# A change to a kernel

A Trainium2 kernel in raw Bass. Each change is traced through the code before it is run; then its result is given, and at the end why.

## The inputs

From the reference program:

~~~python
kernel_name = 'mk_hybrid_d1_jaxref_r4_ea9ce1'
~~~

The reference program's inputs, by name, type and shape:

~~~text
L0_attn_a_x: float32 [4, 1024, 512]
L0_attn_a_in_proj_w: float32 [2192, 512]
L0_attn_a_conv_w: float32 [1152, 4]
L0_attn_a_conv_b: float32 [1152]
L0_attn_a_dt_bias: float32 [16]
L0_attn_a_A_log: float32 [16]
L0_attn_a_D: float32 [16]
L0_attn_a_norm_w: float32 [1024]
L0_attn_a_out_proj_w: float32 [512, 1024]
L0_attn_b_in_proj_w: float32 [512, 2368]
L0_attn_b_conv_w: float32 [1280, 4]
L0_attn_b_conv_b: float32 [1280]
L0_attn_b_A_log: float32 [64]
L0_attn_b_D: float32 [64]
L0_attn_b_dt_bias: float32 [64]
L0_attn_b_norm_w: float32 [1024]
L0_attn_b_out_proj_w: float32 [1024, 512]
L0_ffn_in_gamma: float32 [512]
L0_ffn_in_beta: float32 [512]
L0_ffn_agg_w: float32 [512, 512]
L0_ffn_agg_b: float32 [512]
L0_ffn_pn_gamma: float32 [512]
L0_ffn_pn_beta: float32 [512]
L0_ffn_d1_w: float32 [512, 2048]
L0_ffn_d1_b: float32 [2048]
L0_ffn_d2_w: float32 [2048, 512]
L0_ffn_d2_b: float32 [512]
L0_ffn_bc_w: float32 [512, 512]
L0_ffn_bc_b: float32 [512]
L0_ffn_gate_w: float32 [512, 512]
L0_ffn_gate_b: float32 [512]
L0_ffn_out_gamma: float32 [512]
L0_ffn_out_beta: float32 [512]
~~~

## The kernel

This version passes the check below. Parts that the changes do not touch are left out, as marked.

~~~python
from contextlib import ExitStack
import concourse.bass as bass
from concourse import mybir
F32 = mybir.dt.float32
F32R = mybir.dt.float32r
BF16 = mybir.dt.bfloat16
ALU = mybir.AluOpType
ACT = mybir.ActivationFunctionType
P = 128
DM = 512
KD = DM // P
E = 1024
KE = E // P
BATCH, SEQ = 4, 1024
TOK = BATCH * SEQ
# ... lines 16 to 18 left out
TAPS = 4
# ... lines 20 to 40 left out
class Mixer:
    def __init__(self, tag, heads, head_dim, state, eps, gate_scale, conv_scale, gate_first):
        self.tag, self.H, self.HP, self.N = tag, heads, head_dim, state
        self.eps, self.gate_scale, self.conv_scale, self.gate_first = eps, gate_scale, conv_scale, gate_first
# ... lines 45 to 48 left out
        self.blocks = [(E + b * P, P) for b in range(KE + 2 * state // P)]
        self.dt_col = 2 * E + 2 * state
# ... lines 51 to 60 left out
def build_constants(nc, ctx, ffn):
# ... lines 62 to 85 left out
    with nc.Block() as block:
        @block.scalar
        def _(act):
            with nc.allow_non_contiguous_dma(reason="small vectors"):
                for name, dst in c["ffn"].items():
                    if name != "d1_b":
                        act.dma_start(dst[:], ffn[name].rearrange("(k p) -> p k", p=P)).then_inc(c["ffn_loaded"], 16)
# ... lines 93 to 97 left out
        def _(pool):
            k = [0]
            def step(ins):
                ins.then_inc(made, 1)
# ... lines 102 to 128 left out
        def _(dve):
# ... lines 130 to 142 left out
def mixer_phase(nc, cfg, c, mem, psum, x_src, x_dst, w):
    H, HP, N, NS = cfg.H, cfg.HP, cfg.N, cfg.slots
    NB = len(cfg.blocks)
    NSET, R = cfg.sets, cfg.rows
    FOLD = 2 * N == P
    PADDED = HP < 32
# ... lines 149 to 154 left out
    with ctx:
        def sb(name, shape, dt=F32):
            return ctx.enter_context(nc.sbuf_tensor(f"{cfg.tag}_{name}", shape, dt))
        signals = []
        def sig(name):
            signals.append(ctx.enter_context(nc.semaphore(f"{cfg.tag}_{name}")))
            return signals[-1]
        w_in = sb("w_in", [P, KD, cfg.proj])
        w_out = sb("w_out", [P, KE, DM])
        conv_w = sb("conv_w", [P, NB, TAPS])
        conv_b = sb("conv_b", [P, NB])
        norm_w = sb("norm_w", [P, KE])
        dt_bias = sb("dt_bias", [P, H])
        a_log = sb("a_log", [P, H])
        a_low, a_high = sb("a_low", [P, H]), sb("a_high", [P, H])
        d_skip = sb("d_skip", [P, H])
        x_in = sb("x_in", [P, 2, DM])
# ... lines 172 to 179 left out
        xs = sb("xs", [P, KE, SUP])
        bcs = sb("bcs", [P, 2, SUP])
        z_raw = sb("z_raw", [P, KE, SUP])
        zs = sb("zs", [P, KE, SUP])
        raw, sp_e = sb("raw", [P, 2, H]), sb("sp_e", [P, 2, H])
        dt = sb("dt", [P, 2, H])
        a_step = sb("a_step", [P, 2, H])
        aa = sb("aa", [P, 2, NS, 4, 8])
        xt = sb("xt", [P, 2, E])
        bt = sb("bt", [P, 2, N])
        xdt = sb("xdt", [P, 2, H // 2, 48]) if PADDED else sb("xdt", [P, 2, H, HP])
        cs3 = sb("cs3", [P, 3, 2, H])
        e3 = sb("e3", [P, 3, 2, H])
# ... lines 193 to 196 left out
        y1 = sb("y1", [P, E])
        skip = sb("skip", [P, E])
        xw = sb("xw", [P, E])
        state = sb("state", [P, E // 2]) if FOLD else sb("state", [P, E])
        e_fold = sb("e_fold", [P, 2, H // 2]) if FOLD else None
        yz = sb("yz", [P, KE, P])
        sq = sb("sq", [P, KE, P])
        rs = sb("rs", [P, P])
        rv, rr, rt = sb("rv", [P, 1]), sb("rr", [P, 1]), sb("rt", [P, 1])
# ... lines 206 to 212 stand in the diff
        res_loaded = [sig("res_loaded0"), sig("res_loaded1")]
        stored = [sig("stored0"), sig("stored1")]
        v_chain = sig("v_chain")
        a_chain = sig("a_chain")
        var_ready = sig("var_ready")
        r0_ready = sig("r0_ready")
        xn_ready = sig("xn_ready")
        work_full = sig("work_full")
# ... lines 221 to 263 left out
        blocks = [f"blk{b}" for b in range(NB)]
        fill0, fill1 = spread(["dt"] + blocks, NS), spread(["z1", "z2"], NS)
        b_and_g = ["BG"] if FOLD else ["BT", "GT"]
        def state_steps(j):
            return [f"state{j}"] if FOLD else [f"state{j}a", f"state{j}b"]
# ... lines 269 to 297 left out
        pro_steps = ["xnT0", "xnT1", "dt"] + blocks + ["z0", "z1", "z2", "sums", "small0"]
# ... lines 299 to 311 left out
        FIRST = len(pro_steps)
        LOOP = FIRST + len(first_uses)
        LAST = LOOP + (NSUP - 2) * len(loop_uses)
        def prologue():
            return Section(pro_steps, 0, 0, None, 0, 1, None)
        def first():
            return Section(first_uses, FIRST, FIRST % 2, 0, 1, 2, (pro_steps[-2:], None, 0))
# ... lines 319 to 330 left out
        def freed(eng, name, i, n):
# ... lines 332 to 358 left out
            elif name[:5] == "state":
# ... lines 360 to 363 left out
                eng.wait_ge(rv_ready, FREE + i * 2 + (name == "rt0"))
            elif name in ("out0", "pout"):
                eng.wait_ge(out_done, FREE + i * 2 + (name == "out0"))
            else:
                raise ValueError(name)
        with nc.Block() as block:
            @block.sync
            def _(sp):
# ... lines 372 to 391 stand in the diff
                def load_res(i, j):
                    sp.wait_ge(stored[j], STORED + 16 * i)
                    sp.dma_start(x_res[:, j, :], tile_src[2 * i + j]).then_inc(res_loaded[j], 16)
                def store(i, j):
                    sp.wait_ge(out_done, FREE + 2 * i + j + 1)
                    sp.dma_start(tile_dst[2 * i + j], x_res[:, j, :]).then_inc(stored[j], 16)
                def step(i, m, prev, nxt):
                    if m is not None:
                        load_x(m)
# ... lines 401 to 406 left out
                load_x(1)
                load_res(0, 0)
                step(0, 2, None, 1)
                with sp.Fori(0, NSUP - 3) as r:
# ... lines 411 to 414 left out
                for s in stored:
                    sp.wait_ge(s, STORED + 16 * NSUP)
            @block.tensor
            def _(pe):
                def project(dst, col, m):
                    for k in range(KD):
                        mm = nc.tensor.matmul(dst, w_in[:, k, col:col + m], xnT[:, k, :],
# ... lines 422 to 428 left out
                def use(name, sec):
# ... lines 430 to 442 left out
                    elif name == "dt":
                        pe.wait_ge(xnT_ready, FREE + 2 * n + 2)
                        for j in range(2):
                            for k in range(KD):
                                mm = nc.tensor.matmul(bank[:, j * H:(j + 1) * H], xnT[:, k, j * P:(j + 1) * P],
                                                      w_in[:, k, cfg.dt_col:cfg.dt_col + H],
                                                      start=(k == 0), stop=(k == KD - 1))
                    elif name[:3] == "blk":
                        col, m = cfg.blocks[int(name[3:])]
                        mm = project(bank[0:m, 0:SUP], col, m)
# ... lines 453 to 469 left out
                    elif name == "sums":
                        pe.wait_ge(aa_ready, n + 1)
                        for k, tri in enumerate((tri_le, tri_gt, ones)):
                            mm = nc.tensor.matmul(bank[:, k * 2 * H:(k + 1) * 2 * H], tri[:],
# ... lines 474 to 478 left out
                    elif name[:5] == "small":
# ... lines 480 to 486 left out
                    elif name[:4] == "yoff":
                        j, q = int(name[4]), "ab".index(name[5])
                        pe.wait_ge(state_ready, FREE + 2 * (2 * i + j))
                        if FOLD:
                            c_half = bcs[N:P, 0, j * P:(j + 1) * P] if q else bcs[0:N, 1, j * P:(j + 1) * P]
                            mm = nc.tensor.matmul(bank[:, :], c_half, state[q * N:(q + 1) * N, :], start=True, stop=True)
                        else:
                            mm = nc.tensor.matmul(bank[:, :], bcs[0:N, 1, j * P:(j + 1) * P],
                                                  state[0:N, q * 512:(q + 1) * 512], start=True, stop=True)
                    elif name[:5] == "state":
# ... lines 497 to 506 left out
                    elif name in ("rs0", "prs"):
                        pe.wait_ge(sq_done, FREE + 2 * (2 * i + (name == "rs0")))
                        for b in range(KE):
# ... lines 510 to 515 left out
                    else:
                        pe.wait_ge(yz_done, FREE + 2 * (2 * i + (name == "out0")))
                        for k in range(KE):
                            mm = nc.tensor.matmul(bank[:, :], yz[:, k, :], w_out[:, k, :],
                                                  start=(k == 0), stop=(k == KE - 1))
# ... lines 521 to 537 left out
                def ydiag_slot(tile, j, s):
                    pe.wait_ge(m_ready, FREE + tile * NS + s + 1)
                    if PADDED:
                        for odd in range(2):
                            for q in range(4):
                                mm = nc.tensor.matmul(ybank[32 * q:32 * q + 32, s * P:(s + 1) * P],
                                                      xdt[:, j, 4 * s + q, 16 * odd:16 * odd + 32],
                                                      decay[:, slot_buffer(j, s), 2 * q + odd, :],
                                                      start=False, stop=True, skip_group_check=True)
                    else:
                        for b in range(4):
                            for q in range(2):
                                mm = nc.tensor.matmul(ybank[64 * q:64 * q + 64, (4 * s + b) * P:(4 * s + b + 1) * P],
                                                      xdt[:, j, 8 * s + 2 * b + q, :],
# ... lines 552 to 554 left out
                def ident_add(tile):
                    pe.wait_ge(y1x_ready, FREE + tile + 1)
                    pe.wait_ge(yz_done, FREE + 2 * tile)
                    if not cfg.gate_first:
                        pe.wait_ge(sq_done, FREE + 2 * tile)
                    for b in range(KE):
# ... lines 561 to 564 left out
                def run(sec, steps):
                    for name in steps:
                        if is_use(name):
                            use(name, sec)
                        elif name[:5] == "ident":
                            ident_add(2 * sec.i + int(name[5]))
                        else:
                            kind, s = name.split(".")
                            j = int(kind[-1])
                            if kind[:3] == "seg":
                                seg_pair(2 * sec.i + j, int(s))
                            else:
                                if s == "0":
# ... lines 578 to 586 stand in the diff
                run(last_but_one(), schedule(True, True))
                run(last(), schedule(True, False))
                run(epilogue(), epi_steps)
            @block.scalar
            def _(act):
                steps = Steps()
                def link(ins):
                    ins.then_inc(a_chain, 1)
                    act.wait_ge(a_chain, steps.next())
                def norm_rsqrt(m):
                    act.wait_ge(var_ready, m + 1)
                    link(nc.scalar.activation(ln_r[:], ln_v[:], ACT.Ln))
                    nc.scalar.activation(ln_r[:], ln_r[:], ACT.Exp, scale=-0.5).then_inc(r0_ready, 1)
# ... lines 600 to 608 left out
                def block_copy(sec, b):
                    m = cfg.blocks[b][1]
# ... lines 611 to 615 left out
                    nc.scalar.activation(cv[0:m, b, :], bank[0:m, 0:SUP], ACT.Identity, bias=conv_b[0:m, b:b + 1],
                                         scale=conv_w[0:m, b, TAPS - 1:TAPS]).then_inc(tap_ready, 1)
# ... lines 618 to 622 left out
                def silus(sec):
# ... lines 624 to 626 left out
                    nc.scalar.activation(xs[:], cv[:, 0:KE, :], ACT.Silu).then_inc(silu_done, 1)
                    act.wait_ge(y1_ready, FREE + 4 * n)
                    if FOLD:
                        nc.scalar.activation(bcs[:, 0, :], cv[:, KE, :], ACT.Silu)
                        nc.scalar.activation(bcs[0:N, 1, :], cv[N:P, KE, :], ACT.Silu).then_inc(silu_done, 1)
                    else:
                        nc.scalar.activation(bcs[:], cv[:, KE:NB, :], ACT.Silu).then_inc(silu_done, 1)
                def gate_silu(i):
                    act.wait_ge(yz_done, FREE + 4 * i)
                    nc.scalar.activation(zs[:], z_raw[:], ACT.Silu, scale=cfg.gate_scale
# ... lines 637 to 662 left out
                def square(tile):
                    for half in range(2):
# ... lines 665 to 668 left out
                        src = yz[:, cols, :] if cfg.gate_first else \
                            ybank[:, half * 512:(half + 1) * 512].rearrange("p (b t) -> p b t", b=4)
                        nc.scalar.activation(sq[:, cols, :], src, ACT.Square).then_inc(sq_done, 1)
# ... lines 672 to 684 left out
                def supertile(sec, prev, nxt):
# ... lines 686 to 714 left out
                    for p in range(NP):
# ... lines 716 to 718 left out
                            slot_exp(sec, 1, 2 * p + 2)
                            slot_exp(sec, 1, 2 * p + 3)
                        if p == 0 and sec.ln is not None:
                            norm_rsqrt(sec.ln)
                        if nxt:
                            fills(sec, fill1[2 * p + 1])
                    if nxt:
                        sums_exp(sec.n)
# ... lines 727 to 740 stand in the diff
                for b in range(NB):
                    block_copy(sec, b)
                for k in range(3):
                    z_copy(sec, f"z{k}")
                norm_rsqrt(1)
                sums_exp(0)
                silus(sec)
                supertile(first(), False, True)
# ... lines 749 to 760 left out
            def _(dve):
                steps = Steps()
                def link(ins):
                    ins.then_inc(v_chain, 1)
                    dve.wait_ge(v_chain, steps.next())
                def norm_stats(n):
                    dve.wait_ge(x_loaded, 16 * n + 16)
                    nc.vector.bn_stats(stats[:, 0, :], x_in[:, 0, :])
                    link(nc.vector.bn_stats(stats[:, 1, :], x_in[:, 1, :]))
                    nc.vector.memset(carrier[:], 0.0)
                    nc.vector.bn_aggr(mv[:, 0, :], stats[:, 0, :])
                    link(nc.vector.bn_aggr(mv[:, 1, :], stats[:, 1, :]))
                    nc.vector.tensor_scalar(ln_v[:], mv[:, :, 1], LN_EPS, None, ALU.add).then_inc(var_ready, 1)
                def norm_apply(n):
                    dve.wait_ge(r0_ready, n + 1)
                    newton_rsqrt(dve, nc, link, ln_r[:], ln_v[:], ln_t[:])
                    dve.wait_ge(xnT_ready, FREE + 2 * n)
                    for j in range(2):
                        nc.vector.tensor_scalar(xn[:, j, :], x_in[:, j, :], mv[:, j, 0:1], ln_r[:, j:j + 1],
                                                ALU.subtract, ALU.mult).then_inc(xn_ready, 1)
                def dt_raw(sec):
                    dve.wait_ge(work_full, sec.full("dt"))
                    nc.vector.tensor_tensor(raw[:], sec.bank("dt")[:, 0:2 * H].rearrange("p (j h) -> p j h", j=2),
                                            dt_bias[:].unsqueeze(1).to_broadcast([P, 2, H]), ALU.add
# ... lines 785 to 788 left out
                def dt_finish(sec):
# ... lines 790 to 792 left out
                    link(nc.vector.tensor_tensor(a_step[:], dt[:], a_low[:].unsqueeze(1).to_broadcast([P, 2, H]),
                                                 ALU.mult))
                    link(nc.vector.tensor_scalar(a_step[:], a_step[:], -1.0, FLOOR, ALU.mult, ALU.max))
                    link(nc.vector.tensor_tensor(a_step[:], a_step[:], a_high[:].unsqueeze(1).to_broadcast([P, 2, H]),
                                                 ALU.mult))
                def conv_blocks(sec, group):
                    dve.wait_ge(tap_ready, FREE + sec.n * NB + group[-1] + 1)
                    for t in range(HALO):
                        for b in group:
                            m = cfg.blocks[b][1]
                            ins = nc.vector.scalar_tensor_tensor(
                                out=cv[0:m, b, :], in0=pre[0:m, b, t:t + SUP], scalar=conv_w[0:m, b, t:t + 1],
                                in1=cv[0:m, b, :], op0=ALU.mult, op1=ALU.add)
                            if t == HALO - 1:
                                ins.then_inc(conv_done, 1)
                            else:
                                ins.then_inc(v_chain, 1)
# ... lines 810 to 823 left out
                def next_decays(sec):
                    n = sec.n
                    dve.wait_ge(hilo_ready, FREE + 2 * n)
                    steps4 = a_step[:].rearrange("p j (g e) -> p (j g) e", e=8).unsqueeze(2).to_broadcast(
# ... lines 828 to 832 left out
                def make_xdt(sec, j):
# ... lines 834 to 838 left out
                    if PADDED:
                        xt4 = xt[:, j, :].rearrange("p (h o q) -> p h o q", o=2, q=HP)
                        dt4 = dt[:, j, :].rearrange("p (h o) -> p h o", o=2)
                        for odd in range(2):
                            ins = nc.vector.tensor_tensor(xdt[:, j, :, 32 * odd:32 * odd + HP], xt4[:, :, odd, :],
                                                          dt4[:, :, odd:odd + 1].to_broadcast([P, H // 2, HP]),
                                                          ALU.mult)
                        ins.then_inc(xdt_done, 1)
                    else:
                        nc.vector.tensor_tensor(xdt[:, j], xt[:, j, :].rearrange("p (h q) -> p h q", h=H),
                                                dt[:, j, :].unsqueeze(2).to_broadcast([P, H, HP]), ALU.mult
                                                ).then_inc(xdt_done, 1)
                def sums(sec):
                    dve.wait_ge(work_full, sec.full("sums"))
                    dve.wait_ge(e3_ready, FREE + sec.n)
                    nc.vector.tensor_copy(cs3[:].rearrange("p a j h -> p (a j h)"), sec.bank("sums")[:, 0:6 * H]
                                          ).then_inc(cs3_ready, 1)
                def masked_gt(sec):
# ... lines 857 to 860 left out
                    nc.vector.tensor_tensor(gt[:], sec.bank(b_and_g[-1])[:, GCOL:GCOL + 2 * P].rearrange("p (j l) -> p j l", j=2),
                                            tri_le[:].unsqueeze(1).to_broadcast([P, 2, P]), ALU.mult
                                            ).then_inc(gt_ready, 1)
                def small_sums(sec, j):
                    dve.wait_ge(work_full, sec.full(f"small{j}"))
                    sums_of = sec.bank(f"small{j}")[0:R, 0:NSET * P]
# ... lines 867 to 871 left out
                def exponent_sides(tile):
# ... lines 873 to 880 left out
                    nc.vector.tensor_tensor(c["rhs"][0][0:R], l_side[0:R, 0].unsqueeze(1).to_broadcast([R, 8, P]),
                                            c["of_head"][0:R].unsqueeze(2).to_broadcast([R, 8, P]), ALU.mult
                                            ).then_inc(rhs_ready[0], 1)
                def from_state(sec, j):
                    tile = 2 * sec.i + j
                    for q in range(2):
# ... lines 887 to 893 left out
                        hh = H // 2
                        nc.vector.tensor_tensor(y1[:, q * 512:(q + 1) * 512].rearrange("p (h q) -> p h q", h=hh),
                                                sec.bank(name)[:, :].rearrange("p (h q) -> p h q", h=hh),
                                                e3[:, 0, j, q * hh:(q + 1) * hh].unsqueeze(2).to_broadcast([P, hh, HP]),
                                                ALU.mult).then_inc(y1_ready, 1)
                def slot_mult(sec, j, s):
# ... lines 900 to 904 left out
                    nc.vector.tensor_tensor(d, d, gt[:, j].unsqueeze(1).to_broadcast([P, 8, P]), ALU.mult
                                            ).then_inc(m_ready, 1)
                def state_add(sec, j):
                    tile = 2 * sec.i + j
                    dve.wait_ge(dec_done, FREE + tile + 1)
                    if FOLD:
                        dve.wait_ge(work_full, sec.full(f"state{j}"))
                        nc.vector.tensor_tensor(state[:], state[:], sec.bank(f"state{j}")[:, :], ALU.add
                                                ).then_inc(state_ready, 2)
                        return
                    for q in range(2):
                        name = f"state{j}" + "ab"[q]
                        dve.wait_ge(work_full, sec.full(name))
                        half = state[0:N, q * 512:(q + 1) * 512]
# ... lines 919 to 933 left out
                def rms_var(sec, name):
                    dve.wait_ge(work_full, sec.full(name))
                    nc.vector.tensor_scalar(rv[:], sec.bank(name)[:, 0:1], 1.0 / E, cfg.eps, ALU.mult, ALU.add
# ... lines 937 to 946 left out
                def supertile(sec, prev, nxt):
# ... lines 948 to 992 left out
                    for p in range(NP):
# ... lines 994 to 996 left out
                        if p == 0 and sec.ln is not None:
                            norm_stats(sec.ln)
                        if p == min(1, NP - 1) and sec.ln is not None:
                            norm_apply(sec.ln)
                    if nxt:
                        sums(sec)
                        small_sums(sec, 0)
                    state_add(sec, 1)
                    gate(sec, 1)
                    if nxt:
                        exponent_sides(2 * sec.n)
# ... lines 1008 to 1033 stand in the diff
                    conv_blocks(sec, list(range(b, min(b + 2, NB))))
                next_decays(sec)
                keep_column(sec)
                halo(sec)
                norm_stats(1)
                norm_apply(1)
# ... lines 1040 to 1045 stand in the diff
                with dve.Fori(0, NSUP - 3) as r:
                    steps.section(r * per + base)
                    supertile(body(r), True, True)
                    assert steps.n == per, (steps.n, per)
                steps.section((NSUP - 3) * per + base)
                supertile(last_but_one(), True, True)
                supertile(last(), True, False)
                sec = epilogue()
                square_sums(sec, "prs")
# ... lines 1055 to 1058 left out
            def _(pool):
                def second_rhs(tile):
                    pool.wait_ge(l_side_ready, tile + 1)
                    nc.gpsimd.tensor_tensor(c["rhs"][1][:], l_side[:, 1].unsqueeze(1).to_broadcast([P, 8, P]),
                                            c["of_head"][:].unsqueeze(2).to_broadcast([P, 8, P]), ALU.mult
                                            ).then_inc(rhs_ready[1], 1)
                def tile_steps(i, j):
# ... lines 1066 to 1069 left out
                    if j == 0:
                        pool.wait_ge(kcol_ready, i + 1)
                        nc.gpsimd.tensor_tensor(e3[:, 0:3:2, 0, :], e3[:, 0:3:2, 0, :],
                                                kcol[:].unsqueeze(2).to_broadcast([P, 2, H]), ALU.mult
                                                ).then_inc(kept, 1)
                        pool.wait_ge(kept, FREE + i + 1)
                        if FOLD:
                            pool.wait_ge(dec_done, FREE + tile)
                            for q in range(2):
                                rows, heads = slice(q * N, (q + 1) * N), slice(q * H // 2, (q + 1) * H // 2)
                                one = ones[rows, 0:H].rearrange("p (j h) -> p j h", j=2)
                                ins = nc.gpsimd.tensor_tensor(e_fold[rows], e3[rows, 2, :, heads], one, ALU.mult)
                            ins.then_inc(folded, 1)
                            pool.wait_ge(folded, FREE + i + 1)
                    pool.wait_ge(xt_ready, FREE + 4 * i + 2 * j + 2)
                    nc.gpsimd.tensor_tensor(skip[:].rearrange("p (h q) -> p h q", h=H),
                                            xt[:, j, :].rearrange("p (h q) -> p h q", h=H),
                                            d_skip[:].unsqueeze(2).to_broadcast([P, H, HP]), ALU.mult
# ... lines 1088 to 1093 left out
                    if PADDED:
                        xw4 = xw[:].rearrange("p (h o q) -> p h o q", o=2, q=HP)
                        e4 = e3[:, 1, j, :].rearrange("p (h o) -> p h o", o=2)
                        for odd in range(2):
                            ins = nc.gpsimd.tensor_tensor(xw4[:, :, odd, :], xdt[:, j, :, 32 * odd:32 * odd + HP],
                                                          e4[:, :, odd:odd + 1].to_broadcast([P, H // 2, HP]), ALU.mult)
                        ins.then_inc(xw_ready, 1)
                    else:
                        nc.gpsimd.tensor_tensor(xw[:].rearrange("p (h q) -> p h q", h=H), xdt[:, j],
                                                e3[:, 1, j, :].unsqueeze(2).to_broadcast([P, H, HP]), ALU.mult
                                                ).then_inc(xw_ready, 1)
                    pool.wait_ge(xw_ready, FREE + tile + 1)
                    by_head = state[:].rearrange("p (h q) -> p h q", q=HP)
                    decays = e_fold[:, j, :] if FOLD else e3[:, 2, j, :]
                    nc.gpsimd.tensor_tensor(by_head, by_head,
                                            decays.unsqueeze(2).to_broadcast([P, H // 2 if FOLD else H, HP]), ALU.mult
# ... lines 1110 to 1116 stand in the diff
        clear_signals(nc, signals)
def ffn_phase(nc, tag, c, psum, x_src, x_dst, w):
    K_STEPS, HID = 4, 2048
    KH = HID // P
    COLS = 32
    NQ = P // COLS
    MB = KH // NQ
    NT = 4
    GT = NT * P
    GROUPS = TOK // GT
    AHEAD = 3
    RAW = 2
    PLACES = ("mean", "var", "d1", "hid", "d2", "col")
    PRODUCTS = [(1, 3, 2, 1, 2, 1), (0, 1, 1, 1, 2, 1), (0, 1, 1, 1, 2, 1), (1, 3, 2, 1, 2, 1)]
    TILES = {"mean": (0,), "var": (1, 2), "d1": (3,)}
    assert GROUPS == 2 * BATCH and AHEAD < K_STEPS and sum(map(sum, PRODUCTS)) == RAW * KD * KD
    EPS = 1e-6
    ident = c["ident"]
    src_t = x_src.rearrange("(g t p) d -> g p t d", p=P, t=NT)
    dst_t = x_dst.rearrange("(g t p) d -> g p t d", p=P, t=NT)
    ctx = ExitStack()
    with ctx:
        def sb(name, shape, dt=F32):
            return ctx.enter_context(nc.sbuf_tensor(f"{tag}_{name}", shape, dt))
        signals = []
        def sig(name):
            signals.append(ctx.enter_context(nc.semaphore(f"{tag}_{name}")))
            return signals[-1]
# ... lines 1145 to 1149 left out
        x_in, x_res0 = [sb(f"x_in{k}", [P, NT, DM]) for k in range(2)], sb("x_res", [P, NT, DM])
# ... lines 1151 to 1182 left out
        x_loaded = [sig("x_loaded0"), sig("x_loaded1")]
# ... lines 1184 to 1194 left out
        msg_ready = sig("msg_ready")
        stats_ready, shift_ready = sig("stats_ready"), sig("shift_ready")
        x1_ready, x1T_full, x1T_ready = sig("x1_ready"), sig("x1T_full"), sig("x1T_ready")
        gate_full, gate_taken, raw_ready = sig("gate_full"), sig("gate_taken"), sig("raw_ready")
        o_ready, o_full = sig("o_ready"), sig("o_full")
        stats2_ready, r_out_ready = sig("stats2_ready"), sig("r_out_ready")
        res_beta, tq_ready, done = sig("res_beta"), sig("tq_ready"), sig("done")
        with nc.Block() as block:
# ... lines 1203 to 1210 stand in the diff
                        sp.wait_ge(stored[n % 2], 16 * (n // 2))
                    elif n == 1:
                        sp.wait_ge(delta_full, K_STEPS + 2)
                    sp.dma_start(x_res[n % 2][:], src_t[n]).then_inc(res_loaded[n % 2], 16)
                def store(n):
                    sp.wait_ge(done, NT * (n + 1))
                    sp.dma_start(dst_t[n], x_res[n % 2][:]).then_inc(stored[n % 2], 16)
                sp.dma_start(last[:], x_src.rearrange("(b s) d -> b s d", b=BATCH)[:, SEQ - 1, :]
                             ).then_inc(last_loaded, 16)
                sp.dma_start(agg_w[:], w["agg_w"].rearrange("(k p) n -> p k n", p=P)).then_inc(w_agg, 16)
                load_x(0)
                sp.dma_start(d1_w[:], w["d1_w"].rearrange("(k p) n -> p k n", p=P)).then_inc(w_d1, 16)
                sp.dma_start(gate_w[:], w["gate_w"].rearrange("(k p) n -> p k n", p=P)).then_inc(w_gate, 16)
                sp.dma_start(d2_w[:], w["d2_w"].rearrange("(k p) n -> p k n", p=P)).then_inc(w_d2, 16)
                load_x(1)
                sp.dma_start(bc_w[:], w["bc_w"].rearrange("(k p) n -> p k n", p=P)).then_inc(w_bc, 16)
                for dst, name in ((gamma_row, "out_gamma"), (beta_row, "out_beta")):
# ... lines 1228 to 1243 stand in the diff
            def _(pe):
                def prepare(n, t):
                    pe.wait_ge(x1_ready, NT * n + t + 1)
                    if NT * n + t >= 2:
                        pe.wait_ge(x1T_ready, NT * n + t - 1)
                    for k in range(KD):
                        mm = nc.tensor.transpose(work[t % 2][:, k * P:(k + 1) * P], x1[:, t, k * P:(k + 1) * P],
                                                 ident[:])
                    mm.then_inc(x1T_full, 1)
# ... lines 1253 to 1263 left out
                def beside(step, place):
                    if 1 <= step < AHEAD:
                        for t in TILES.get(place, ()):
                            prepare(step, t)
                    for _ in range(PRODUCTS[step][PLACES.index(place)]):
# ... lines 1269 to 1283 left out
                def to_columns(count):
                    pe.wait_ge(delta_ready, count)
                    for m in range(KD):
                        mm = nc.tensor.matmul(col_ps[:, m * BATCH:(m + 1) * BATCH], delta_rows[:, m * P:(m + 1) * P],
                                              batch_of[:], start=True, stop=True)
                    mm.then_inc(col_full, 1)
                pe.wait_ge(rows_ready, 1)
                for k in range(KD):
# ... lines 1292 to 1299 stand in the diff
                to_columns(1)
                for step in range(K_STEPS):
                    pe.wait_ge(th_ready, step + 1)
                    for k in range(KD):
# ... lines 1304 to 1309 stand in the diff
                    for k in range(KD):
                        mm = nc.tensor.matmul(var_ps, c["mean_w"][:], sq[:, k, :], start=(k == 0), stop=(k == KD - 1))
                    mm.then_inc(var_full, 1)
                    beside(step, "var")
                    pe.wait_ge(t_ready, step + 2)
                    if step == 0:
                        pe.wait_ge(w_d1, 16)
                    for k in range(KD):
# ... lines 1318 to 1338 left out
                    beside(step, "col")
# ... lines 1340 to 1343 left out
                for n in range(GROUPS):
                    nx, ah = n + RAW, n + AHEAD
                    if nx < GROUPS:
                        logits(nx, 0)
                        logits(nx, 1)
                    for t in range(NT):
                        back(n, t)
                        if ah < GROUPS:
                            prepare(ah, t)
                    if nx < GROUPS:
                        logits(nx, 2)
                        logits(nx, 3)
            @block.scalar
            def _(act):
                def norm(n, t):
                    if t == 0:
                        act.wait_ge(shift_ready, n + 1)
                        if n >= 1:
# ... lines 1362 to 1367 stand in the diff
                        act.wait_ge(o_full, NT)
                    nc.scalar.copy(x1T[n][:, :, t * P:(t + 1) * P], work[t % 2][:, :].rearrange("p (k q) -> p k q", k=KD)
                                   ).then_inc(x1T_ready, 1)
                def sigmoid(n, m):
                    act.wait_ge(gate_full, KD * n + m + 1)
                    if m == 0 and n == GROUPS - 1:
                        act.wait_ge(o_full, NT)
                    nc.scalar.activation(gate[n][:, m, :], ybank[:, (m % 2) * 512:(m % 2 + 1) * 512], ACT.Sigmoid,
# ... lines 1376 to 1407 left out
                for n in range(GROUPS):
                    nx, ah = n + RAW, n + AHEAD
                    if nx < GROUPS:
# ... lines 1411 to 1414 left out
                    if ah < GROUPS:
                        for t in range(NT):
                            x1T_copy(ah, t)
                    if nx < GROUPS:
                        sigmoid(nx, 2)
                        sigmoid(nx, 3)
                    if ah + 1 < GROUPS:
# ... lines 1422 to 1424 left out
            def _(dve):
                count = [0]
                def link(ins):
                    count[0] += 1
                    ins.then_inc(v_chain, 1)
                    dve.wait_ge(v_chain, count[0])
                def over_k(vec):
                    return vec[:].unsqueeze(1).to_broadcast([P, KD, BATCH])
                def over_b(vec, blocks=KD):
                    return vec[:].unsqueeze(2).to_broadcast([P, blocks, BATCH])
                def normalise_last(k, eps):
# ... lines 1436 to 1439 left out
                    ins = nc.vector.tensor_scalar(last[:], last[:], l_mv[:, 0:1], l_r[:], ALU.subtract, ALU.mult)
                    if k:
                        ins.then_inc(rows_ready, 1)
                    else:
                        link(ins)
                def statistics(n):
                    dve.wait_ge(x_loaded[n % 2], 16 * (n // 2 + 1))
                    for t in range(NT):
                        ins = nc.vector.bn_stats(stats[:, t, :], x_in[n % 2][:, t, :])
                    return ins
                def aggregate(n):
                    if n >= 1:
                        dve.wait_ge(shift_ready, n)
                    nc.vector.memset(carrier[:], 0.0)
                    for t in range(NT):
                        ins = nc.vector.bn_aggr(mv[:, t, :], stats[:, t, :])
                    ins.then_inc(stats_ready, 1)
# ... lines 1457 to 1464 left out
                def back_statistics(n):
                    for t in range(NT):
                        dve.wait_ge(o_full, NT * n + t + 1)
                        ins = nc.vector.bn_stats(stats2[:, t, :], o_ps[t])
                    link(ins)
                    nc.vector.memset(carrier[:], 0.0)
                    for t in range(NT):
                        ins = nc.vector.bn_aggr(mv2[:, t, :], stats2[:, t, :])
                    ins.then_inc(stats2_ready, 1)
# ... lines 1474 to 1483 left out
                    xr = x_res[n % 2][:, t, :]
                    nc.vector.scalar_tensor_tensor(out=xr, in0=tq[:, t, :], scalar=r_out[:, t:t + 1], in1=xr,
                                                   op0=ALU.mult, op1=ALU.add).then_inc(done, 1)
                t4 = tt[:, :, 0:BATCH]
                nc.vector.memset(tt[:], 0.0)
                nc.vector.memset(hid[:], 0.0)
                link(nc.vector.tensor_reduce(batch_of[:], ident[:].rearrange("p (q c) -> p c q", c=COLS)[:, 0:BATCH, :],
                                             mybir.AxisListType.X, ALU.add))
                dve.wait_ge(last_loaded, 16)
# ... lines 1493 to 1504 stand in the diff
                nc.vector.tensor_tensor(th[:], col3, over_b(agg_b), ALU.add).then_inc(th_ready, 1)
                for step in range(K_STEPS):
                    ahead = step + 1
                    dve.wait_ge(mean_full, step + 1)
                    dve.wait_ge(th_ready, step + 1)
                    link(nc.vector.scalar_tensor_tensor(out=cen[:], in0=mean_ps.unsqueeze(1).to_broadcast(
                        [P, KD, BATCH]), scalar=-1.0, in1=th[:], op0=ALU.mult, op1=ALU.add))
                    nc.vector.tensor_tensor(sq[:], cen[:], cen[:], ALU.mult).then_inc(sq_ready, 1)
# ... lines 1513 to 1518 left out
                    if ahead <= AHEAD:
                        counted = statistics(ahead)
                    dve.wait_ge(hid_rows_full, step + 1)
                    nc.vector.tensor_copy(hid_rows[:], hid_rows_ps).then_inc(hid_rows_ready, 1)
                    if ahead <= AHEAD:
                        link(counted)
# ... lines 1525 to 1528 left out
                    if ahead <= AHEAD:
                        aggregate(ahead)
# ... lines 1531 to 1543 left out
                for n in range(GROUPS):
# ... lines 1545 to 1552 left out
                    if ah < GROUPS:
                        link(statistics(ah))
                        aggregate(ah)
# ... lines 1556 to 1559 left out
                for t in range(NT):
                    centre(GROUPS - 1, t)
                for t in range(NT):
                    finish(GROUPS - 1, t)
            @block.gpsimd
            def _(pool):
                count = [0]
                def link(ins):
                    count[0] += 1
                    ins.then_inc(p_chain, 1)
                    pool.wait_ge(p_chain, count[0])
                def in_scale(n):
                    pool.wait_ge(stats_ready, n + 1)
                    if n >= 1:
                        pool.wait_ge(x1_ready, NT * n)
# ... lines 1575 to 1602 left out
                for n in range(GROUPS):
                    ah = n + AHEAD + 1
                    if ah < GROUPS:
                        in_scale(ah)
                    out_scale(n)
                    if n >= 1 and n + 1 < GROUPS:
# ... lines 1609 to 1611 left out
def build(nc, out, **a):
# ... lines 1613 to 1615 left out
    mixer_a = Mixer("a", heads=16, head_dim=64, state=64, eps=1e-6, gate_scale=1.0, conv_scale=1.0, gate_first=True)
    mixer_b = Mixer("b", heads=64, head_dim=16, state=128, eps=1e-5, gate_scale=0.25, conv_scale=0.5,
# ... lines 1618 to 1621 left out
    with ExitStack() as ctx:
# ... lines 1623 to 1629 left out
        for k, stage in enumerate(STAGES):
            src, dst = route[k], route[k + 1]
            if stage == "A":
                mixer_phase(nc, mixer_a, c, None, psum, src, dst, part("L0_attn_a_"))
            elif stage == "B":
                mixer_phase(nc, mixer_b, c, None, psum, src, dst, part("L0_attn_b_"))
            else:
                ffn_phase(nc, f"f{k}", c, psum, src, dst, part("L0_ffn_"))
# ... lines 1638 to 1657 left out
~~~

## The check

Each version is built for the chip and then run in the instruction-level simulator with its race detector on. The run must end, and the outputs must be finite and agree with the reference within bounds. A version can fail by a data race, a semaphore race, a deadlock, NaN or inf, wrong values, a read of memory that it has not written, or a refusal by the build. The simulator fills memory that was never written with NaN and refuses most reads of bytes that still belong to an earlier tile.

## Change 1, to the kernel above

~~~diff
--- before.py
+++ after.py
@@ -206,7 +206,9 @@
         kcol = sb("kcol", [P, 1])
         carrier = sb("carrier", [P, 1])
         work, seg, ybank = psum["work"], psum["seg"], psum["y"]
-        weights = sig("weights")
+        xbc_loaded, z_loaded, out_loaded = sig("xbc_loaded"), sig("z_loaded"), sig("out_loaded")
+        small_loaded = sig("small_loaded")
+        conv_scaled, w_out_ready = sig("conv_scaled"), sig("w_out_ready")
         setup_v = sig("setup_v")
         setup_a = sig("setup_a")
         x_loaded = sig("x_loaded")
@@ -372,20 +374,10 @@
                 for s in stored:
                     sp.sem_inc(s, STORED)
                 sp.dma_start(x_in[:], xs_src[0]).then_inc(x_loaded, 16)
-                n_w = [0]
-                def load(dst, src):
-                    sp.dma_start(dst, src).then_inc(weights, 16)
-                    n_w[0] += 16
-                load(w_in[:], w["in_proj"].rearrange("(t p) n -> p t n", p=P))
-                with nc.allow_non_contiguous_dma(reason="small vectors"):
-                    for b, (col, m) in enumerate(cfg.blocks):
-                        load(conv_w[0:m, b, :], w["conv_w"][col - E:col - E + m, :])
-                        load(conv_b[0:m, b:b + 1], w["conv_b"][col - E:col - E + m].rearrange("(p a) -> p a", a=1))
-                    load(norm_w[:], w["norm_w"].rearrange("(k p) -> p k", p=P))
-                for dst, name in ((dt_bias, "dt_bias"), (a_log, "A_log"), (d_skip, "D")):
-                    load(dst[:], w[name].rearrange("(a h) -> a h", a=1).to_broadcast([P, H]))
-                load(w_out[:], w["out_proj"].rearrange("(k p) n -> p k n", p=P))
-                cfg.weight_count = n_w[0]
+                w_cols = w["in_proj"].rearrange("(t p) n -> p t n", p=P)
+                sp.dma_start(w_in[:, :, E:], w_cols[:, :, E:]).then_inc(xbc_loaded, 16)
+                sp.dma_start(w_in[:, :, 0:E], w_cols[:, :, 0:E]).then_inc(z_loaded, 16)
+                sp.dma_start(w_out[:], w["out_proj"].rearrange("(k p) n -> p k n", p=P)).then_inc(out_loaded, 16)
                 def load_x(m):
                     sp.wait_ge(xn_ready, FREE + 2 * m)
                     sp.dma_start(x_in[:], xs_src[m]).then_inc(x_loaded, 16)
@@ -578,9 +570,11 @@
                                     pe.wait_ge(xdt_done, FREE + 2 * sec.i + j + 1)
                                 ydiag_slot(2 * sec.i + j, j, int(s))
                 pe.sem_inc(ydiag_done, FREE + 2)
-                pe.wait_ge(weights, cfg.weight_count)
-                pe.wait_ge(setup_v, 3)
-                run(prologue(), pro_steps)
+                pe.wait_ge(xbc_loaded, 16)
+                run(prologue(), pro_steps[:-5])
+                pe.wait_ge(z_loaded, 16)
+                run(prologue(), pro_steps[-5:])
+                pe.wait_ge(w_out_ready, 1)
                 run(first(), schedule(False, True))
                 with pe.Fori(0, NSUP - 3) as r:
                     run(body(r), schedule(True, True))
@@ -727,14 +721,20 @@
                         silus(sec)
                 for s in (xnT_ready, tap_ready, z_ready, silu_done, xt_ready, bt_ready, exp_done, sq_done, e3_ready):
                     act.sem_inc(s, FREE)
+                with nc.allow_non_contiguous_dma(reason="small vectors"):
+                    for dst, name in ((dt_bias, "dt_bias"), (a_log, "A_log"), (d_skip, "D")):
+                        act.dma_start(dst[:], w[name].rearrange("(a h) -> a h", a=1).to_broadcast([P, H])
+                                      ).then_inc(small_loaded, 16)
+                    act.dma_start(conv_w[:], w["conv_w"].rearrange("(b p) t -> p b t", p=P)).then_inc(small_loaded, 16)
+                    act.dma_start(conv_b[:], w["conv_b"].rearrange("(b p) -> p b", p=P)).then_inc(small_loaded, 16)
+                    act.dma_start(norm_w[:], w["norm_w"].rearrange("(k p) -> p k", p=P)).then_inc(small_loaded, 16)
                 nc.scalar.preload_act_table_set(EXP_LN_TABLE)
-                act.wait_ge(weights, cfg.weight_count)
+                sec = prologue()
+                norm_rsqrt(0)
                 act.wait_ge(setup_v, 1)
                 nc.scalar.activation(a_low[:], a_low[:], ACT.Exp)
                 nc.scalar.activation(a_high[:], a_high[:], ACT.Exp).then_inc(setup_a, 1)
-                act.wait_ge(setup_v, 3)
-                sec = prologue()
-                norm_rsqrt(0)
+                act.wait_ge(conv_scaled, 1)
                 xnT_copy(sec, 0)
                 xnT_copy(sec, 1)
                 softplus(sec)
@@ -1008,26 +1008,24 @@
                 for s in (xn_ready, raw_ready, conv_done, halo_done, xdt_done, hilo_ready, y1_ready, state_ready,
                           yz_done, out_done, rs_ready, rv_ready, m_ready):
                     dve.sem_inc(s, FREE)
-                dve.wait_ge(weights, cfg.weight_count)
+                sec = prologue()
+                norm_stats(0)
+                norm_apply(0)
                 nc.vector.memset(aa[:], 0.0)
-                nc.vector.memset(state[:], 0.0)
-                nc.vector.memset(xdt[:], 0.0)
                 nc.vector.memset(pre[:, :, 0:HALO], 0.0)
+                dve.wait_ge(small_loaded, 16 * 6)
                 link(nc.vector.tensor_scalar(a_low[:], a_log[:], 44.0, None, ALU.min))
                 link(nc.vector.tensor_tensor(a_high[:], a_log[:], a_low[:], ALU.subtract))
                 nc.vector.tensor_scalar(a_high[:], a_high[:], 80.0, None, ALU.min).then_inc(setup_v, 1)
                 if cfg.conv_scale != 1.0:
-                    for b, (_, m) in enumerate(cfg.blocks):
-                        nc.vector.tensor_scalar(conv_w[0:m, b, :], conv_w[0:m, b, :], cfg.conv_scale, None, ALU.mult)
-                for k in range(KE):
-                    ins = nc.vector.tensor_scalar(w_out[:, k, :], w_out[:, k, :], norm_w[:, k:k + 1], None, ALU.mult)
-                ins.then_inc(setup_v, 1)
+                    nc.vector.tensor_scalar(conv_w[:], conv_w[:], cfg.conv_scale, None, ALU.mult).then_inc(conv_scaled, 1)
+                else:
+                    dve.sem_inc(conv_scaled, 1)
+                nc.vector.memset(state[:], 0.0)
+                nc.vector.memset(xdt[:], 0.0)
+                dve.wait_ge(conv_scaled, 1)
                 dve.wait_ge(setup_a, 1)
-                dve.sem_inc(setup_v, 1)
                 dve.sem_inc(y1_added, FREE)
-                sec = prologue()
-                norm_stats(0)
-                norm_apply(0)
                 dt_raw(sec)
                 dt_finish(sec)
                 for b in range(0, NB, 2):
@@ -1040,6 +1038,10 @@
                 sums(sec)
                 small_sums(sec, 0)
                 exponent_sides(0)
+                dve.wait_ge(out_loaded, 16)
+                for k in range(KE):
+                    ins = nc.vector.tensor_scalar(w_out[:, k, :], w_out[:, k, :], norm_w[:, k:k + 1], None, ALU.mult)
+                ins.then_inc(w_out_ready, 1)
                 supertile(first(), False, True)
                 base = steps.section(0)
                 per = 2 + 3 + 3 + 2 + 2 * NB + 2 * 4
@@ -1110,7 +1112,7 @@
                                             ).then_inc(dec_done, 1)
                 for s in (skip_done, y1x_ready, dec_done, kept, xw_ready, folded):
                     pool.sem_inc(s, FREE)
-                pool.wait_ge(weights, cfg.weight_count)
+                pool.wait_ge(small_loaded, 16 * 6)
                 with pool.Fori(0, NSUP) as i:
                     tile_steps(i, 0)
                     tile_steps(i, 1)
@@ -1203,8 +1205,6 @@
             @block.sync
             def _(sp):
                 def load_x(n):
-                    if n >= 2:
-                        sp.wait_ge(x1_ready, NT * (n - 1))
                     sp.dma_start(x_in[n % 2][:], src_t[n]).then_inc(x_loaded[n % 2], 16)
                 def load_res(n):
                     if n >= 2:
@@ -1228,16 +1228,11 @@
                     sp.dma_start(dst[:], w[name].rearrange("(a d) -> a d", a=1).to_broadcast([P, DM])
                                  ).then_inc(rows_loaded, 16)
                 load_res(0)
-                load_x(2)
-                load_x(3)
                 load_res(1)
-                load_x(4)
                 for n in range(GROUPS):
                     store(n)
                     if n + 2 < GROUPS:
                         load_res(n + 2)
-                    if n + 5 < GROUPS:
-                        load_x(n + 5)
                 for s in stored:
                     sp.wait_ge(s, 16 * (GROUPS // 2))
             @block.tensor
@@ -1292,8 +1287,6 @@
                     mm = nc.tensor.matmul(col_ps[:, k * BATCH:(k + 1) * BATCH], last[:, k * P:(k + 1) * P],
                                           ident[0:BATCH, 0:BATCH], start=True, stop=True)
                 mm.then_inc(lastT_full, 1)
-                for t in range(NT):
-                    prepare(0, t)
                 pe.wait_ge(t_ready, 1)
                 pe.wait_ge(w_agg, 16)
                 row_product(agg_w)
@@ -1304,6 +1297,8 @@
                         mm = nc.tensor.matmul(mean_ps, c["mean_w"][:], th[:, k, :], start=(k == 0), stop=(k == KD - 1))
                     mm.then_inc(mean_full, 1)
                     if step == 0:
+                        for t in range(NT):
+                            prepare(0, t)
                         pe.wait_ge(w_gate, 16)
                     beside(step, "mean")
                     pe.wait_ge(sq_ready, step + 1)
@@ -1362,6 +1357,9 @@
                             act.wait_ge(x1T_full, NT * n)
                     nc.scalar.activation(x1[:, t, :], x_in[n % 2][:, t, :], ACT.Identity, bias=shift[:, t:t + 1],
                                          scale=r_in[:, t:t + 1]).then_inc(x1_ready, 1)
+                    if t == NT - 1 and n + 2 < GROUPS:
+                        act.wait_ge(x1_ready, NT * (n + 1))
+                        act.dma_start(x_in[n % 2][:], src_t[n + 2]).then_inc(x_loaded[n % 2], 16)
                 def x1T_copy(n, t):
                     act.wait_ge(x1T_full, NT * n + t + 1)
                     if t == 0 and n == GROUPS - 1:
@@ -1493,12 +1491,12 @@
                 normalise_last(0, LN_EPS)
                 normalise_last(1, EPS)
                 link(statistics(0))
-                aggregate(0)
                 dve.wait_ge(lastT_full, 1)
                 dve.wait_ge(c["ffn_loaded"], c["ffn_count"])
                 col3 = col_ps.rearrange("p (k b) -> p k b", k=KD)
                 link(nc.vector.tensor_tensor(t4, col3, over_b(in_gamma), ALU.mult))
                 nc.vector.tensor_tensor(t4, t4, over_b(in_beta), ALU.add).then_inc(t_ready, 1)
+                aggregate(0)
                 dve.wait_ge(delta_full, 1)
                 nc.vector.tensor_copy(delta_rows[:], delta_ps).then_inc(delta_ready, 1)
                 dve.wait_ge(col_full, 1)
~~~

### Trace

1. Hunks in order.
   - Signals: `weights` becomes `xbc_loaded`, `z_loaded`, `out_loaded`, `small_loaded`, `conv_scaled`, `w_out_ready`.
   - Mixer sync: `w_in` is loaded as columns E: and 0:E, then `w_out`. The small loads go away.
   - Mixer tensor: the prologue is split at `pro_steps[-5:]`, with new waits.
   - Mixer scalar: six small DMAs, `norm_rsqrt(0)` earlier, and a wait on `conv_scaled`.
   - Mixer vector: norm 0 first, memsets moved, one whole `conv_w` scaling, and `w_out` scaling after `exponent_sides(0)`.
   - Mixer pool: waits on `small_loaded`.
   - FFN sync: loads of n >= 2 are removed.
   - FFN tensor: `prepare(0, t)` moves into step 0.
   - FFN scalar: a DMA into `x_in[n % 2]` follows norm t=3.
   - FFN vector: `aggregate(0)` moves after `t_ready`.

2. Do the new small loads cover the same bytes? Blocks are `(E + b * P, P)` for b below KE + 2*state/P. Mixer a has 9 blocks (1152 channels) and mixer b has 10 (1280), each of m = 128. Old block b took channels b*128 to b*128+127, and `"(b p) t -> p b t"` gives the same placement. `conv_b` follows the same map. Every operand is SBUF or DRAM, and the queue is ACT, which may issue a plain DMA. Shapes match `[P, NB, TAPS]` and `[P, NB]`.

3. Count of `small_loaded`: three row vectors, `conv_w`, `conv_b` and `norm_w` make six DMAs, so 96. Vector and pool both wait for `16 * 6`, the full total. No partial count is used, so the mixing of completions between DMAs in flight does not matter.

4. Are the `w_in` halves waited for before use? `pro_steps` ends in z0, z1, z2, sums, small0, so `[:-5]` holds xnT0, xnT1, dt and the blocks. Blocks start at column E and dt at 2E+2N, all inside E:. The z projections read 0:E and run after `pe.wait_ge(z_loaded, 16)`. Each semaphore has one DMA. `prologue()` builds two Sections with equal arguments, so bank numbering by name should be the same; the class body is left out.

5. Vector and scalar startup: can they block each other?
   - Vector: `norm_stats(0)` needs x_loaded 16 from the first sync DMA and posts var_ready 1. `norm_apply(0)` waits r0_ready 1 and xnT_ready FREE.
   - Scalar: it posts FREE, issues the DMAs without waiting, and `norm_rsqrt(0)` waits var_ready 1, then posts r0_ready.
   - Vector then waits small_loaded 96 and posts setup_v 1 and conv_scaled.
   - Scalar takes setup_v 1, runs both Exp and posts setup_a. Vector takes it.

   The order is acyclic. The `link` counts come from program order on each engine, and `base = steps.section(0)` is still taken after the first supertile, so `per` is unaffected.

6. Is `conv_w` final when scalar reads it? In mixer b, `tensor_scalar(conv_w[:] ...).then_inc(conv_scaled, 1)` posts on completion. In mixer a, `dve.sem_inc(conv_scaled, 1)` is a sequencer increment and proves nothing about vector datapath work that vector has not waited for. It follows the sequencer's wait for 96, though, and only DMA data has to be covered. Scalar has `act.wait_ge(conv_scaled, 1)` before `block_copy`. Vector also waits for it before `conv_blocks`, which settles the same-engine read after write. `a_low` and `a_high` are linked before setup_v, and setup_a rides on the second Exp.

7. setup_v 3 was what held the tensor engine back from `state` and `xdt`. What holds it now? `state_ready` gets FREE at once, so the yoff wait of tile 0 passes without the memset. But `pe.wait_ge(w_out_ready, 1)` stands before `run(first(), ...)`, and that increment sits on the last `w_out` multiply, later on the strict FIFO vector queue than `memset(state[:])` and `memset(xdt[:])`. Prologue steps use neither buffer. Pool touches `state` only after `kcol_ready`, which `keep_column(sec)` appears to supply after the memsets (its body is left out), and after xw, which follows `xdt_done`.

8. Could the late `w_out` scaling deadlock? Vector reaches it after `small_sums(sec, 0)` and `exponent_sides(0)`. The sums and small0 banks are filled by `pro_steps[-5:]`, before the tensor engine waits on `w_out_ready`. `norm_apply(1)` needs scalar's `norm_rsqrt(1)` and both xnT copies, all in scalar's prologue. Lines 873 to 880, with the waits of `exponent_sides`, are left out; tile 0 has no previous user of the rhs buffers in its own mixer's phase. `w_out` itself waits out_loaded 16, and `norm_w` is under the 96. Pool's first reads of `d_skip` are covered by its own wait.

9. Memset neighbours: `pre[:, :, 0:HALO]` and `aa` are written before vector's wait for 96. Scalar writes `pre` beyond the halo columns as the tap layout suggests; that line is left out, but `in0=pre[0:m, b, t:t + SUP]` fits it. Vector reads `pre` in `conv_blocks`, many instructions and semaphore waits later. Padded columns of `xdt` are zeroed before `make_xdt` on the same queue.

10. FFN loads: x_in[0] takes n = 0, 2, 4, 6 and x_in[1] takes 1, 3, 5, 7. After norm(0,3) scalar waits x1_ready 4 and loads group 2; after norm(5,3) it waits 24 and loads group 7; n = 6 and 7 load nothing. Removed was a wait of `NT * (n - 1)` for load n, which for n+2 is NT*(n+1), the same value. Is vector's bn_stats read of the slot finished too? norm(n) starts after shift_ready n+1, which pool derives from stats_ready n+1, after linked statistics(n). That closes the overwrite.

11. `x_loaded[n % 2]` now has increments from two queues. Can they meet the same wait? Group 2's DMA is issued only after norm(0), which depends on vector having passed x_loaded[0] >= 16. Group 3 stands likewise behind x_loaded[1] >= 16. Hence each wait of 16*(n//2+1) has one possible set of increments.

12. Load progress: vector's `statistics(2)` in step 1 needs norm(0), and `statistics(3)` in step 2 needs norm(1), whose shift comes from `aggregate(1)` in step 0. Scalar's ordering of norm and step work is left out. The dependence of each load on x1_ready is unchanged, and the new scalar wait concerns only its own earlier activations.

13. `prepare(0, t)` after the first mean product: is there a cycle? Vector posts t_ready 1, then runs `aggregate(0)` before waiting delta_full. The tensor engine no longer waits for x1 there, so it forms delta and columns; vector posts th_ready 1; mean_full is posted before the transposes. Then x1_ready 1 to 4 come through aggregate(0), pool and scalar; t=2 and 3 need x1T_ready 1 and 2 from scalar copies of t=0 and 1. Nothing in that chain needs var_full. Step 0's raw products follow prepare, so `x1T` order and x1T_full counts stay 1 to 4.

14. Could transposes into `work` now collide with vector reading `mean_ps`? The views' bank assignments are left out. In the earlier order, scalar's copies of t=2 and t=3 from `work` had no printed wait before the agg, column and mean products, and `prepare(step, 0)` already ran in the mean place. So shared banks would have collided there too; this is inference, not a printed line. Vector's `aggregate(0)` reads `stats`, linked by `link(statistics(0))`, and statistics(1) comes later, behind vector's own `dve.wait_ge(th_ready, step + 1)`, whose increment is on a vector instruction after `aggregate(0)`.

15. No fault was found on the printed lines. The riskiest new access is the tensor engine's read of `state` in tile 0, closed by `pe.wait_ge(w_out_ready, 1)`; next is the `x_in` reload, closed by `act.wait_ge(x1_ready, NT * (n + 1))` with shift_ready behind it. What remains is hidden: scalar's FFN order, the bank views, and any leftover use of `weights`. The forecast is a pass.

Verdict before the run: it passes the check (chance of passing: 86 in 100).

### Result

The version passed the check.

## Why change 1 passed

A near version failed with a semaphore race:

~~~text
SemaphoreRace: Activation (I-1535) waits for semaphore $108 a_setup_v >= 1, which can be met by DVE (I-2116) (incremented it to 1) and also by DVE (I-2117) (incremented it to 2): on hardware the wait may pass after either.
~~~

From that version to this one:

~~~diff
--- before.py
+++ after.py
@@ -209,5 +209,5 @@
         xbc_loaded, z_loaded, out_loaded = sig("xbc_loaded"), sig("z_loaded"), sig("out_loaded")
         small_loaded = sig("small_loaded")
-        w_out_ready = sig("w_out_ready")
+        conv_scaled, w_out_ready = sig("conv_scaled"), sig("w_out_ready")
         setup_v = sig("setup_v")
         setup_a = sig("setup_a")
@@ -735,5 +735,5 @@
                 nc.scalar.activation(a_low[:], a_low[:], ACT.Exp)
                 nc.scalar.activation(a_high[:], a_high[:], ACT.Exp).then_inc(setup_a, 1)
-                act.wait_ge(setup_v, 2)
+                act.wait_ge(conv_scaled, 1)
                 xnT_copy(sec, 0)
                 xnT_copy(sec, 1)
@@ -1019,10 +1019,10 @@
                 nc.vector.tensor_scalar(a_high[:], a_high[:], 80.0, None, ALU.min).then_inc(setup_v, 1)
                 if cfg.conv_scale != 1.0:
-                    nc.vector.tensor_scalar(conv_w[:], conv_w[:], cfg.conv_scale, None, ALU.mult).then_inc(setup_v, 1)
+                    nc.vector.tensor_scalar(conv_w[:], conv_w[:], cfg.conv_scale, None, ALU.mult).then_inc(conv_scaled, 1)
                 else:
-                    dve.sem_inc(setup_v, 1)
+                    dve.sem_inc(conv_scaled, 1)
                 nc.vector.memset(state[:], 0.0)
                 nc.vector.memset(xdt[:], 0.0)
-                dve.wait_ge(setup_v, 2)
+                dve.wait_ge(conv_scaled, 1)
                 dve.wait_ge(setup_a, 1)
                 dve.sem_inc(y1_added, FREE)
@@ -1491,5 +1491,5 @@
                 normalise_last(0, LN_EPS)
                 normalise_last(1, EPS)
-                counted = statistics(0)
+                link(statistics(0))
                 dve.wait_ge(lastT_full, 1)
                 dve.wait_ge(c["ffn_loaded"], c["ffn_count"])
@@ -1497,5 +1497,4 @@
                 link(nc.vector.tensor_tensor(t4, col3, over_b(in_gamma), ALU.mult))
                 nc.vector.tensor_tensor(t4, t4, over_b(in_beta), ALU.add).then_inc(t_ready, 1)
-                link(counted)
                 aggregate(0)
                 dve.wait_ge(delta_full, 1)
~~~

`setup_v` was the easiest place to break. Scalar reads `a_low` and `a_high` after `act.wait_ge(setup_v, 1)`, and the last write, the `80.0` min, carries `.then_inc(setup_v, 1)`. In this version that is the only printed increment of `setup_v`, so value 1 has one meaning.

The near version put the conv signal on the same semaphore. The message names `a_setup_v`, so this is mixer a, where `conv_scale` is 1.0 and the `else` branch ran `dve.sem_inc(setup_v, 1)`. I-2116 and I-2117 are the min and that `sem_inc`, the only two increments of `setup_v` that mixer a runs in that version. By the PSUM page, a sequencer-only instruction waits only for earlier ones to be dispatched, not completed. Its increment can therefore land first and let scalar's Exp read `a_high` before the min has finished. The message states the fault: the wait can be met by either increment. The FFN lines of the same diff touch `v_chain`, not `setup_v`, and play no part in this message.

`conv_scaled` gives the second event its own name. Vector and scalar wait for it separately, and its early increment in mixer a promises only data already covered by `dve.wait_ge(small_loaded, 16 * 6)`.

The original kernel also counted `setup_v` to 3. There the second increment sat on a vector `w_out` multiply in the same FIFO, and the `sem_inc` came only after `dve.wait_ge(setup_a, 1)`, hence after scalar's wait.

The trace in hindsight. The forecast was right. Step 6 came nearest: it saw that `dve.sem_inc(conv_scaled, 1)` is a sequencer increment that "proves nothing about vector datapath work" that vector has not waited for, and that mixer a needs only loaded data. It and step 5 never said that `setup_v` now has one increment, the point the near version fails on.

Recounted: 9 and 10 blocks, 96 for six DMAs, reload waits of 4 up to 24, `x1T_ready` 1 and 2.

Steps 4, 7, 8, 9, 10, 12, 13 and 14 rested partly on left-out lines: the Section class, `keep_column`, `exponent_sides`, `pre` writers and other readers such as `halo`, pool's increment of `shift_ready`, scalar's FFN order, and bank views. The pass settles these for the simulator only; a chip was not run.

To carry over. When a startup handshake is re-cut, list every increment of each semaphore; if a bare `sem_inc` follows a completion increment on the same semaphore with no wait or explicit drain between them, a lower-value wait elsewhere can be met by either, so give the second event its own semaphore.
